# A change to a kernel

A Trainium2 kernel in Tile for eight cores. Each change is traced through the code before it is run; then its result is given, and at the end why.

## The inputs

From the reference program:

~~~python
kernel_name = 'mk_conv_preact_d2_conv_nhwc768_r2_1bedc6'
~~~

The reference program's inputs, by name, type and shape, before any split over the cores:

~~~text
x: bfloat16 [2, 48, 48, 384]
L0_conv_registers: bfloat16 [16, 384]
L0_conv_qkv_w: bfloat16 [1152, 384]
L0_conv_qkv_b: bfloat16 [1152]
L0_conv_out_w: bfloat16 [384, 384]
L0_conv_out_b: bfloat16 [384]
L1_conv_router_w: bfloat16 [4, 384]
L1_conv_router_b: bfloat16 [4]
L1_conv_fc1_w: bfloat16 [4, 96, 384]
L1_conv_fc1_b: bfloat16 [4, 96]
L1_conv_fc2_w: bfloat16 [4, 384, 96]
L1_conv_fc2_b: bfloat16 [4, 384]
~~~

## The kernel

This version passes the check below.

~~~python
import numpy as np
from concourse import mybir, bass
from concourse.libnrt import get_dma_mask_from_physical, PhysicalAddress, logical_to_physical_core_id
BF = mybir.dt.bfloat16
F32 = mybir.dt.float32
ACT = mybir.ActivationFunctionType
ALU = mybir.AluOpType
AX = mybir.AxisListType
POOL = mybir.EngineType.Pool
NPB = mybir.dt.np(BF)
NEG = -1.0e30
G = [list(range(8))]
SCALE = 1.0 / float(np.sqrt(np.float32(32.0)))
KS = [0, 7, 14, 21, 28, 35, 41]
SN = [126] * 5 + [108, 126]
HALF = [[(0, 0, 10), (1, 4, 17), (2, 11, 24), (3, 18, 24)],
        [(3, 24, 31), (4, 25, 38), (5, 32, 44), (6, 38, 48)]]
def input_shard_spec():
    return {"x": ("core_a", ("core_b", "hbm"), None, None)}
def _clip(v, lo, hi):
    return max(lo, min(hi, v))
def _consts():
    bfc = np.zeros((128, 606), np.float32)
    bfc[:, 0:128] = np.eye(128)
    for j in range(4):
        for kc in range(7):
            for kr in range(18):
                bfc[32 * j + kr, 128 + kc * 18 + kr] = 1
                bfc[32 * j + 18 + kc, 128 + kc * 18 + kr] = 1
    r = np.arange(128)
    bfc[0:96, 510:606] = np.eye(96)
    bfc[96, 510:606] = 1
    bfc[:, 254:382] = ((r[:, None] % 64) // 16 == r[None, :] // 32)
    bfc[:, 382:510] = (r[:, None] // 32 == np.arange(128)[None, :] % 64 // 16)
    fc = np.zeros((128, 144), np.float32)
    fc[:, 0:128] = (r[:, None] // 4 == r[None, :] // 4) / (2304.0 * 12)
    for a in range(4):
        fc[:, 128 + 4 * a:128 + 4 * a + a] = -1e-37
    mr = np.zeros((4, 128, 1008), np.float32)
    for p in range(4):
        A = np.full((18, 12), NEG)
        for q in range(12):
            s = _clip(12 * p + q - 3, 0, 41)
            for kr in range(18):
                if kr < 12:
                    R = 12 * p + kr
                elif kr < 15:
                    R = 12 * p - 3 + kr - 12 if p > 0 else -1
                else:
                    R = 12 * p + 12 + kr - 15 if p < 3 else -1
                if s <= R < s + 7:
                    A[kr, q] = 0
        col = 0
        for half in HALF:
            for t, a, b in half:
                for qc in range(a, b):
                    s = _clip(qc - 3, 0, 41)
                    for j in range(4):
                        mr[p, 32 * j:32 * j + 18, col:col + 12] = A
                        for i in range(7):
                            ok = s <= KS[t] + i < s + 7
                            mr[p, 32 * j + 18 + i, col:col + 12] = 0 if ok else NEG
                    col += 12
        assert col == 1008
    return bfc.astype(NPB), fc, mr.astype(NPB)
def _target(arm, r):
    node = arm.node_id_4
    ph = logical_to_physical_core_id(arm.logical - arm.logical % 8 + r, node)
    return ph, PhysicalAddress.from_phys(ph, node_id=node)
def kernel(tc, ins, outs):
    nc = tc.nc
    out = outs[0]
    xf = ins["x"][:].rearrange("b h w c -> (b h w) c")
    of = out[:].rearrange("b h w c -> (b h w) c")
    bfc_np, fc_np, mr_np = _consts()
    bfc_d = nc.inline_tensor(bfc_np, name="bfc_d")
    fc_d = nc.inline_tensor(fc_np, name="fc_d")
    mr_d = nc.inline_tensor(mr_np, name="mr_d")
    V, A, P, T, S = nc.vector, nc.scalar, nc.gpsimd, nc.tensor, nc.sync
    ET = mybir.EngineType
    with (
        tc.sbuf_pool(name="cst", bufs=1) as cst,
        tc.sbuf_pool(name="wk", bufs=1) as wk,
        tc.sbuf_pool(name="rot", bufs=2) as rot,
        tc.psum_pool(name="ps", bufs=2) as pp,
    ):
        def psS():
            return pp.tile([128, 2, 512], F32, name="pS", tag="s", bufs=2)
        def psM():
            return pp.tile([128, 512], F32, name="pM", tag="mm", bufs=2)
        def psO(tag):
            return pp.tile([128, 512], F32, name="p" + tag, tag=tag, bufs=1)
        def wide(p):
            return p[:].rearrange("p a b -> p (a b)").bitcast(BF)
        bfc = cst.tile([128, 606], BF, name="bfc")
        wn = cst.tile([128, 9, 384], BF, name="wn")
        xt = cst.tile([97, 6, 384], BF, name="xt")
        xh = cst.tile([96, 4, 384], BF, name="xh")
        brow = cst.tile([12, 128], BF, name="brow")
        rg = cst.tile([16, 384], BF, name="rg")
        fc = cst.tile([128, 144], F32, name="fc")
        mr = cst.tile([128, 1008], BF, name="mr")
        won = cst.tile([128, 3, 384], BF, name="won")
        f1n = cst.tile([128, 3, 384], BF, name="f1n")
        f2n = cst.tile([128, 3, 4, 96], BF, name="f2n")
        rw = cst.tile([4, 384], BF, name="rw")
        rb = cst.tile([1, 4], BF, name="rb")
        rb6 = cst.tile([1, 6, 4], BF, name="rb6")
        obp = cst.tile([128, 3], BF, name="obp")
        f2x = cst.tile([128, 384], BF, name="f2x")
        qw = ins["L0_conv_qkv_w"][:].rearrange("(t p) c -> p t c", p=128)
        S.dma_start(out=xt[0:96, :, :], in_=xf.rearrange("(i p) c -> p i c", p=96))
        A.dma_start(out=bfc[:], in_=bfc_d[:])
        A.dma_start(out=wn[:, 0:2, :], in_=qw[:, 0:2, :])
        A.dma_start(out=wn[:, 2:4, :], in_=qw[:, 2:4, :])
        A.preload_act_table_set("natural_log_exp_and_others")
        pid = S.partition_id()
        p4 = pid % 4
        P.dma_start(out=brow[0:9, :], in_=ins["L0_conv_qkv_b"][:].rearrange("(t p) -> t p", p=128))
        P.dma_start(out=rg[:], in_=ins["L0_conv_registers"][:])
        P.dma_start(out=fc[:], in_=fc_d[:])
        f2p = cst.tile([128, 3, 3, 128], BF, name="f2p")
        def perm_f2(ct):
            P.tensor_copy(f2p[:, ct].rearrange("p m (e r) -> p e m r", r=32), f2n[:, ct].rearrange("p e (m r) -> p e m r", r=32))
        ident = bfc[:, 0:128]
        maskL = bfc[:, 128:254]
        regm = bfc[:, 254:382]
        krm = bfc[:, 382:510]
        ident1 = bfc[0:97, 510:606]
        ones = cst.tile([128, 512], BF, name="ones")
        V.memset(ones[:], 1.0)
        half_ = cst.tile([128, 1], F32, name="mhalf")
        V.memset(half_[:], -0.5)
        def p3(ap, ct):
            return ap.rearrange("p (a t) -> p a t", t=3)[:, :, ct]
        xT = cst.tile([128, 3, 48, 18], BF, name="xT")
        bT = cst.tile([128, 9], F32, name="bT")
        b1 = cst.tile([128, 3], F32, name="b1")
        wT = cst.tile([128, 3, 1152], BF, name="wT")
        regT = cst.tile([128, 3, 16], BF, name="regT")
        woT = cst.tile([128, 3, 384], BF, name="woT")
        f1T = cst.tile([128, 3, 384], BF, name="f1T")
        f2T = cst.tile([128, 3, 384], BF, name="f2T")
        rwT = cst.tile([128, 3, 4], BF, name="rwT")
        kreg = cst.tile([128, 3, 128], BF, name="kreg")
        reg8 = cst.tile([128, 3, 8, 16], BF, name="reg8")
        vreg = cst.tile([128, 3, 128], BF, name="vreg")
        xn = cst.tile([128, 3, 48, 18], BF, name="xn")
        QT = cst.tile([128, 3, 576], BF, name="QT")
        KT = cst.tile([128, 3, 864], BF, name="KT")
        Vt = cst.tile([128, 7, 384], BF, name="Vt")
        OT = cst.tile([128, 3, 12, 48], BF, name="OT")
        x1 = cst.tile([128, 3, 12, 48], BF, name="x1")
        st1 = wk.tile([128, 3, 2], F32, name="st1")
        junk = wk.tile([128, 3, 128], F32, name="junk")
        st2 = wk.tile([128, 6, 2], F32, name="st2")
        racc = wk.tile([128, 288], F32, name="racc")
        P.memset(racc[:], 0.0)
        sqj = wk.tile([128, 288], BF, name="sqj")
        sqj2 = wk.tile([128, 288], BF, name="sqj2")
        b2 = wk.tile([128, 3], F32, name="b2")
        b2r = wk.tile([97, 384], BF, name="b2r")
        b2b = wk.tile([128, 3], BF, name="b2b")
        vb = wk.tile([128, 3], BF, name="vb")
        kcut = [0, 28, 48]
        ev1 = wk.tile([128, 8, 6], F32, name="ev1")
        halo = tc.collective(replica_groups=G, shared_outs=[xh[0:48, 0], xh[0:96, 1:3], xh[0:48, 3], ev1[:]], sems=2)
        cc1 = halo.__enter__()
        for arm in tc.SwitchCoreId([POOL], n=256):
            me = arm.logical % 8
            my = int(arm) % 128
            nxt, prv = me // 4 * 4 + (me + 1) % 4, me // 4 * 4 + (me + 3) % 4
            tot = 0
            for to, moves in ((nxt, ((xh[0:48, 0], xt[48:96, 4]), (xh[0:96, 1], xt[0:96, 5]))),
                              (prv, ((xh[0:96, 2], xt[0:96, 0]), (xh[0:48, 3], xt[0:48, 1])))):
                ph, pa = _target(arm, to)
                for dst, src in moves:
                    cc1.remote_dma(dst, src, remote_sem=cc1.sems[0], pid=pa.pnc, routing_id=pa.rid, dma_engine_mask=get_dma_mask_from_physical(my, ph))
                    tot += bin(get_dma_mask_from_physical(ph, my)).count("1")
            cc1.wait_inc(cc1.sems[0], tot, acquire=[xh[0:48, 0], xh[0:96, 1:3], xh[0:48, 3]])
        order = tc.manual_schedule(engines={ET.PE, ET.DVE, ET.Activation, ET.Pool})
        def warm(n):
            pw = psO("o")
            for _ in range(n):
                T.matmul(pw[:], lhsT=ones[:, 0:128], rhs=ones[:], start=True, stop=True)
        def gn_send(st, tagn):
            n = 3 if tagn == "1" else 6
            ev = wk.tile([128, 8, 2 * n], F32, name="ev" + tagn)
            with tc.collective(replica_groups=G, shared_outs=[ev[:]], sems=1) as cc:
                (s,) = cc.sems
                inc = cc.remote_dma_broadcast_einops(ev[:], st[:].rearrange("p a b -> p (a b)"), remote_sem=s, repeat="R p f -> S p R f")
                cc.wait_inc(s, inc, acquire=[ev[:]])
            return ev
        def gn_finish(ev, tagn):
            sm = wk.tile([128, 2], F32, name="sm" + tagn)
            V.tensor_reduce(sm[:], ev[:, bass.ds(b4, 4), :].rearrange("p r (c s) -> p s r c", s=2), axis=AX.XY, op=ALU.add)
            gp = psM()
            T.matmul(gp[:, 0:2], lhsT=fc[:, 0:128], rhs=sm[:], start=True, stop=True)
            sq = wk.tile([128, 1], F32, name="sq" + tagn)
            g2 = wk.tile([128, 1], F32, name="g2" + tagn)
            va = wk.tile([128, 1], F32, name="va" + tagn)
            if tagn == "1":
                V.tensor_scalar(g2[:], gp[:, 0:1], -1.0, None, op0=ALU.mult)
                V.tensor_tensor(sq[:], g2[:], g2[:], op=ALU.mult)
            else:
                A.activation(sq[:], gp[:, 0:1], ACT.Square)
            V.scalar_tensor_tensor(va[:], gp[:, 1:2], 1e-5, sq[:], op0=ALU.add, op1=ALU.subtract)
            if tagn != "1":
                V.tensor_scalar(g2[:], gp[:, 0:1], -1.0, None, op0=ALU.mult)
            rs = wk.tile([128, 1], F32, name="rs" + tagn)
            P.tensor_tensor(rs[:], va[:], half_[:], op=ALU.pow)
            return g2, rs
        def wtrans(dst, src, eng):
            for ct in range(3):
                pm = psM()[:].bitcast(BF)
                for t in range(3):
                    T.transpose(pm[:, 128 * t:128 * t + 128], src(t, ct), ident)
                eng(dst[:, ct, :], pm[:, 0:384])
        with order:
            vp = V.partition_id()
            b4 = V.snap((vp // 4) * 4)
            def late_loads():
                for t in (6, 7, 8):
                    V.tensor_copy(wn[0:1, t, 0:1], st1[0:1, 0, 0:1])
                A.dma_start(out=wn[:, 6:9, :], in_=qw[:, 6:9, :])
                for dst in (won[0:1, 0, 0:1], mr[0:1, 0:1], f1n[0:1, 0, 0:1]):
                    V.tensor_copy(dst, st1[0:1, 0, 0:1])
                S.dma_start(out=won[:], in_=ins["L0_conv_out_w"][:].rearrange("(t p) c -> p t c", p=128))
                S.dma_start(out=mr[:], in_=mr_d[bass.ds(p4, 1), :, :].rearrange("o p c -> (o p) c"))
                V.tensor_copy(f2n[0:1, 0, 0, 0:1], st1[0:1, 0, 0:1])
                S.dma_start(out=f1n[:], in_=ins["L1_conv_fc1_w"][:].rearrange("e h c -> (e h) c").rearrange("(t p) c -> p t c", p=128))
                for ct in range(3):
                    S.dma_start(out=f2n[:, ct], in_=ins["L1_conv_fc2_w"][:, 128 * ct:128 * ct + 128, :].rearrange("e p h -> p e h"))
                S.dma_start(out=obp[:], in_=ins["L0_conv_out_b"][:].rearrange("(p t) -> p t", t=3))
                S.dma_start(out=brow[9:12, :].rearrange("m (e r) -> m e r", r=32), in_=ins["L1_conv_fc1_b"][:].rearrange("e (m r) -> m e r", r=32))
                S.dma_start(out=rw[:], in_=ins["L1_conv_router_w"][:])
                P.memset(f2x[:], 0.0)
                S.dma_start(out=f2x[:].rearrange("(e r) c -> e r c", r=32)[:, 0, :], in_=ins["L1_conv_fc2_b"][:])
                S.dma_start(out=rb[:], in_=ins["L1_conv_router_b"][:].rearrange("(o e) -> o e", o=1))
            warm(6)
            for t in (4, 5):
                V.tensor_copy(wn[0:1, t, 0:1], xt[0:1, 0, 0:1])
            A.dma_start(out=wn[:, 4:6, :], in_=qw[:, 4:6, :])
            sums = psO("d")
            for ct in range(3):
                gr = psM()
                for i in range(6):
                    T.matmul(gr[:, 0:128], lhsT=p3(xt[0:96, i, :], ct), rhs=p3(xt[0:96, i, :], ct), start=i == 0, stop=i == 5)
                for i in range(6):
                    T.matmul(sums[:, ct:ct + 1], lhsT=p3(xt[0:96, i, :], ct), rhs=ones[0:96, 0:1], start=i == 0, stop=i == 5)
                V.scalar_tensor_tensor(junk[:, ct, :], gr[:, 0:128], 1.0, ident, op0=ALU.mult, op1=ALU.mult, accum_out=st1[:, ct, 1:2])
            V.tensor_copy(st1[:, :, 0], sums[:, 0:3])
            cc1.remote_dma_broadcast_einops(ev1[:], st1[:].rearrange("p a b -> p (a b)"), remote_sem=cc1.sems[1], repeat="R p f -> S p R f")
            cc1.wait_inc(cc1.sems[1], 16, acquire=[ev1[:]])
            halo.__exit__(None, None, None)
            late_loads()
            pxs = [wide(psS()), wide(psS())]
            px = [pxs[0][:, 0:1024], pxs[0][:, 1024:2048], pxs[1][:, 0:1024]]
            for ct in range(3):
                for i in range(6):
                    T.transpose(px[ct][:, 96 * i:96 * i + 96], p3(xt[0:96, i, :], ct), ident[0:96, 0:96])
                (V.tensor_copy if ct == 1 else A.copy)(xT[:, ct, :, 0:12].rearrange("p k r -> p r k"), px[ct][:, 0:576].rearrange("p (r k) -> p r k", k=48))
            for ct in range(3):
                pm = psM()[:].bitcast(BF)
                for t in range(4):
                    T.transpose(pm[:, 128 * t:128 * t + 128], p3(wn[:, t, :], ct), ident)
                (V.tensor_copy if ct % 2 == 0 else A.copy)(wT[:, ct, 0:512], pm[:, 0:512])
            pm = psM()[:].bitcast(BF)
            T.transpose(pm[:, 0:9], brow[0:9, :], ident[0:9, 0:9])
            for c in range(3):
                T.transpose(pm[:, 16 + 16 * c:32 + 16 * c], p3(rg[:], c), ident[0:16, 0:16])
            V.tensor_copy(bT[:], pm[:, 0:9])
            V.tensor_copy(regT[:].rearrange("p a b -> p (a b)"), pm[:, 16:64])
            for ct in range(3):
                for i, c0, n in ((0, 576, 48), (1, 624, 96), (2, 720, 96), (3, 816, 48)):
                    T.transpose(px[ct][:, c0:c0 + n], p3(xh[0:n, i, :], ct), ident[0:n, 0:n])
                (V.tensor_copy if ct == 1 else A.copy)(xT[:, ct, :, 12:18].rearrange("p k r -> p r k"), px[ct][:, 576:864].rearrange("p (r k) -> p r k", k=48))
            p45 = psM()[:].bitcast(BF)
            for c in range(3):
                for t in range(4, 6):
                    c0 = 256 * c + 128 * (t - 4)
                    T.transpose(p45[:, c0:c0 + 128], p3(wn[:, t, :], c), ident)
            V.tensor_copy(wT[:, :, 512:768], p45[:, 0:768].rearrange("p (c n) -> p c n", c=3))
            warm(1)
            g2, rs = gn_finish(ev1, "1")
            px = wide(psS())
            for ct in range(3):
                for t in range(6, 9):
                    c0 = 384 * ct + 128 * (t - 6)
                    T.transpose(px[:, c0:c0 + 128], p3(wn[:, t, :], ct), ident)
            A.copy(wT[:, :, 768:1152], px[:, 0:1152].rearrange("p (c n) -> p c n", c=3))
            V.tensor_scalar(xn[:, :, 0:28, :], xT[:, :, 0:28, :], g2[:, 0:1], rs[:, 0:1], op0=ALU.add, op1=ALU.mult)
            P.tensor_copy(reg8[:], regT[:].unsqueeze(2).to_broadcast([128, 3, 8, 16]))
            P.tensor_copy(vb[:], bT[:, 6:9])
            P.tensor_scalar(xn[:, :, 28:48, :], xT[:, :, 28:48, :], g2[:, 0:1], rs[:, 0:1], op0=ALU.add, op1=ALU.mult)
            for ct in range(3):
                perm_f2(ct)
            P.tensor_copy(rb6[:], rb[:].unsqueeze(1).to_broadcast([1, 6, 4]))
            px = wide(psS())
            for ct in range(3):
                for t in range(3):
                    c0 = 384 * ct + 128 * t
                    T.transpose(px[:, c0:c0 + 128], won[:, t, 128 * ct:128 * ct + 128], ident)
            A.copy(woT[:], px[:, 0:1152].rearrange("p (c n) -> p c n", c=3))
            pk = psO("d")
            for g in range(3):
                for ct in range(3):
                    T.matmul(pk[:, 16 * g:16 * g + 16], lhsT=wT[:, ct, 384 + 128 * g:512 + 128 * g], rhs=regT[:, ct, :], start=ct == 0, stop=ct == 2)
            def kreg_evac():
                for g in range(3):
                    V.scalar_tensor_tensor(kreg[:, g, :].rearrange("p (a b) -> p a b", b=16), pk[:, 16 * g:16 * g + 16].unsqueeze(1).to_broadcast([128, 8, 16]), bT[:, 3 + g:4 + g], krm.rearrange("p (a b) -> p a b", b=16), op0=ALU.add, op1=ALU.mult)
            warm(3)
            def early_f():
                fo, fd = psO("o")[:].bitcast(BF), psO("d")[:].bitcast(BF)
                for ct in range(3):
                    for t in range(3):
                        c0 = 384 * (ct % 2) + 128 * t
                        T.transpose((fo if ct < 2 else fd)[:, c0:c0 + 128], p3(f1n[:, t, :], ct), ident)
                for t in range(3):
                    T.transpose(fd[:, 384 + 128 * t:512 + 128 * t], f2p[:, t, 0], ident)
                for ct in range(2):
                    A.copy(f1T[:, ct, :].rearrange("p (m e r) -> p m e r", e=4, r=32), fo[:, 384 * ct:384 * ct + 384].rearrange("p (e m r) -> p m e r", e=4, r=32))
                A.copy(f1T[:, 2, :].rearrange("p (m e r) -> p m e r", e=4, r=32), fd[:, 0:384].rearrange("p (e m r) -> p m e r", e=4, r=32))
                A.copy(f2T[:, 0, :], fd[:, 384:768])
            def late_regs():
                pm = psM()
                for ct in range(3):
                    T.matmul(pm[:, 0:384], lhsT=reg8[:, ct].rearrange("p a b -> p (a b)"), rhs=wT[:, ct, 768:1152], start=ct == 0, stop=ct == 2)
                V.tensor_tensor(vreg[:], pm[:, 0:384].rearrange("p (a b) -> p a b", b=128), regm.unsqueeze(1).to_broadcast([128, 3, 128]), op=ALU.mult)
            def late_f(which, ct):
                pm = psM()[:].bitcast(BF)
                for t in range(3):
                    T.transpose(pm[:, 128 * t:128 * t + 128], p3(f1n[:, t, :], ct) if which == 1 else f2p[:, t, ct], ident)
                if which == 1:
                    V.tensor_copy(f1T[:, ct, :].rearrange("p (m e r) -> p e m r", e=4, r=32), pm[:, 0:384].rearrange("p (e m r) -> p e m r", e=4, r=32))
                else:
                    V.tensor_copy(f2T[:, ct, :], pm[:, 0:384])
            units = [(g, h) for h in range(2) for g in range(3)]
            pts, prs = {}, {}
            def proj_qk(g, h):
                pm = psM()
                for ct in range(3):
                    T.matmul(pm[:, 0:288], lhsT=wT[:, ct, 128 * g:128 * g + 128], rhs=xn[:, ct, 24 * h:24 * h + 24, 0:12], start=ct == 0, stop=ct == 2)
                V.tensor_scalar(QT[:, g, 288 * h:288 * h + 288], pm[:, 0:288], bT[:, g:g + 1], None, op0=ALU.add)
                k0, k1 = kcut[h], kcut[h + 1]
                n = (k1 - k0) * 18
                pm = psM()
                for ct in range(3):
                    T.matmul(pm[:, 0:n], lhsT=wT[:, ct, 384 + 128 * g:512 + 128 * g], rhs=xn[:, ct, k0:k1, :], start=ct == 0, stop=ct == 2)
                V.tensor_scalar(KT[:, g, k0 * 18:k1 * 18], pm[:, 0:n], bT[:, 3 + g:4 + g], None, op0=ALU.add)
            def proj_v(t):
                n = SN[t]
                pm = psM()
                for ct in range(3):
                    T.matmul(pm[0:n, 0:384], lhsT=xn[:, ct].rearrange("p k r -> p (k r)")[:, 18 * KS[t]:18 * KS[t] + n], rhs=wT[:, ct, 768:1152], start=ct == 0, stop=ct == 2)
                V.tensor_copy(Vt[0:n, t, :], pm[0:n, 0:384])
            def scores(g, h, mid=None):
                pm = psO("d")
                T.matmul(pm[:, 0:288], lhsT=kreg[:, g, :], rhs=QT[:, g, 288 * h:288 * h + 288], start=True, stop=True)
                pr_ = rot.tile([128, 288], BF, name="preg", tag="preg", bufs=2)
                A.activation(pr_[:], pm[:, 0:288], ACT.Exp, scale=SCALE)
                prs[g, h] = pr_
                pair = [psS(), psS()]
                pts[g, h] = []
                for j in range(4):
                    q = slice(32 * j, 32 * j + 32)
                    T.matmul(pair[j // 2][0:126, j % 2, 0:504], lhsT=maskL[q, :], rhs=mr[q, 504 * h:504 * h + 504], start=True, stop=False, skip_group_check=True)
                col = 0
                for t, a, b in HALF[h]:
                    n = 12 * (b - a)
                    for j in range(4):
                        q = slice(32 * j, 32 * j + 32)
                        T.matmul(pair[j // 2][0:SN[t], j % 2, col:col + n], lhsT=KT[q, g, 18 * KS[t]:18 * KS[t] + SN[t]], rhs=QT[q, g, 12 * a:12 * b], start=False, stop=True, skip_group_check=True)
                    col += n
                for pr in range(2):
                    pt = rot.tile([128, 2, 504], BF, name="pt", tag="pt", bufs=5)
                    A.activation(pt[0:126], pair[pr][0:126, :, 0:504], ACT.Exp, scale=SCALE)
                    pts[g, h].append(pt)
                    if pr == 0 and mid is not None:
                        mid()
            def pv(g, h):
                o, d = psO("o"), psO("d")
                pt, prg = pts[g, h], prs[g, h]
                for dst, isd in ((d, True), (o, False)):
                    col = 0
                    for si, (t, a, b) in enumerate(HALF[h]):
                        n = 12 * (b - a)
                        q0 = 12 * (a - 24 * h)
                        for j in range(4):
                            q = slice(32 * j, 32 * j + 32)
                            hd = 32 * (4 * g + j)
                            lhs = ones[0:SN[t], 0:32] if isd else Vt[0:SN[t], t, hd:hd + 32]
                            T.matmul(dst[q, q0:q0 + n], lhsT=lhs, rhs=pt[j // 2][0:SN[t], j % 2, col:col + n], start=si == 0, stop=False, skip_group_check=True)
                        col += n
                T.matmul(d[:, 0:288], lhsT=regm[64:128, :], rhs=prg[64:128], start=False, stop=True, skip_group_check=True)
                T.matmul(o[:, 0:288], lhsT=vreg[0:64, g, :], rhs=prg[0:64], start=False, stop=True, skip_group_check=True)
                return o, d
            def norm(g, h, od):
                o, d = od
                ld = rot.tile([128, 288], F32, name="ld", tag="ld", bufs=2)
                A.activation(ld[:], d[:, 0:288], ACT.Ln)
                rc = rot.tile([128, 288], F32, name="rc", tag="rc", bufs=2)
                A.activation(rc[:], ld[:], ACT.Exp, scale=-1.0)
                P.tensor_tensor(racc[:], racc[:], rc[:], op=ALU.add)
                V.tensor_tensor(OT[:, g, :, 24 * h:24 * h + 24].rearrange("p r k -> p k r"), o[:, 0:288].rearrange("p (k r) -> p k r", r=12), rc[:].rearrange("p (k r) -> p k r", r=12), op=ALU.mult)
            po_banks = {}
            def out_close(h, cts):
                for ct in cts:
                    pm = po_banks[h][ct]
                    V.tensor_scalar(x1[:, ct, :, 24 * h:24 * h + 24], pm.rearrange("p (r k) -> p r k", k=24), b2[:, ct:ct + 1], None, op0=ALU.add, op1=ALU.add, accum_out=sth[:, h, ct:ct + 1])
                    A.activation(sqj[:], pm, ACT.Square, bias=b2[:, ct:ct + 1], accum_out=sqh[:, h, ct:ct + 1])
            proj_qk(0, 0)
            kreg_evac()
            proj_v(0)
            proj_v(1)
            scores(0, 0)
            proj_qk(1, 0)
            proj_v(2)
            proj_v(3)
            early_f()
            late_regs()
            scores(1, 0)
            proj_qk(2, 0)
            od = pv(0, 0)
            late_f(2, 1)
            norm(0, 0, od)
            scores(2, 0)
            proj_qk(0, 1)
            proj_v(4)
            od = pv(1, 0)
            late_f(2, 2)
            norm(1, 0, od)
            scores(0, 1)
            proj_qk(1, 1)
            proj_v(5)
            od = pv(2, 0)
            proj_v(6)
            pm = psM()
            for ct in range(3):
                for g in range(3):
                    T.matmul(pm[:, ct:ct + 1], lhsT=p3(woT[:, g, :], ct), rhs=vb[:, g:g + 1], start=g == 0, stop=g == 2)
            V.tensor_tensor(b2[:], pm[:, 0:3], obp[:], op=ALU.add)
            V.tensor_copy(b2b[:], b2[:])
            norm(2, 0, od)
            scores(1, 1)
            proj_qk(2, 1)
            od = pv(0, 1)
            pm = psM()
            for ct in range(3):
                T.matmul(pm[96:97, 128 * ct:128 * ct + 128], lhsT=b2b[:, ct:ct + 1], rhs=ident, start=True, stop=True, tile_position=(0, 96))
            V.tensor_copy(b2r[96:97, :].rearrange("p (a t) -> p t a", t=3), pm[96:97, 0:384].rearrange("p (t a) -> p t a", t=3))
            P.tensor_copy(xt[96:97, 0:6, :], b2r[96:97, :].unsqueeze(1).to_broadcast([1, 6, 384]))
            for ct in range(3):
                pm = psM()
                po_banks[0] = {ct: pm[:, 0:288]}
                for g in range(3):
                    T.matmul(pm[:, 0:288], lhsT=p3(woT[:, g, :], ct), rhs=OT[:, g, :, 0:24], start=g == 0, stop=g == 2)
                xr = x1[:, ct, :, 0:24]
                V.scalar_tensor_tensor(xr, pm[:, 0:288].rearrange("p (r k) -> p r k", k=24), b2[:, ct:ct + 1], xT[:, ct, 0:24, 0:12].rearrange("p k r -> p r k"), op0=ALU.add, op1=ALU.add, accum_out=st2[:, ct, 0:1])
            norm(0, 1, od)
            scores(2, 1, mid=lambda: norm(1, 1, pv(1, 1)))
            for ct in range(3):
                V.scalar_tensor_tensor(sqj[:].rearrange("p (r k) -> p r k", k=24), x1[:, ct, :, 0:24], 1.0, x1[:, ct, :, 0:24], op0=ALU.mult, op1=ALU.mult, accum_out=st2[:, ct, 1:2])
            bank = {}
            def po(i):
                return bank[i][0:96, 0:384]
            def pre_a(i):
                T.matmul(po(i), lhsT=ident1, rhs=xt[:, i, :], start=True, stop=False)
            def pre_b(i, gs):
                for g in gs:
                    T.matmul(po(i), lhsT=OT[:, g].rearrange("p r k -> p (r k)")[:, 96 * i:96 * i + 96], rhs=woT[:, g, :], start=False, stop=False)
            def out_x(ct):
                T.matmul(pb[ct], lhsT=ident, rhs=xT[:, ct, 24:48, 0:12].rearrange("p k r -> p r k"), start=True, stop=False)
            def out_g(ct, gs):
                for g in gs:
                    T.matmul(pb[ct], lhsT=p3(woT[:, g, :], ct), rhs=OT[:, g, :, 24:48], start=False, stop=g == 2)
            pb = [psM()[:, 0:288], psM()[:, 0:288], None]
            w1 = psS()
            bank[0], bank[1] = w1[:, 0], w1[:, 1]
            for ct in (0, 1):
                out_x(ct)
                out_g(ct, [0])
            for i in (0, 1):
                pre_a(i)
                pre_b(i, [0])
            for ct in (0, 1):
                out_g(ct, [1])
            od = pv(2, 1)
            norm(2, 1, od)
            w2 = psS()
            pb[2] = w2[:, 0, 0:288]
            bank[2], bank[3] = w2[:, 1], w2[:, 0]
            out_x(2)
            out_g(2, [0, 1])
            for i in (0, 1):
                pre_b(i, [1])
            pre_a(2)
            pre_b(2, [0, 1])
            for ct in range(3):
                out_g(ct, [2])
            def x1_evac(ct):
                V.tensor_scalar(x1[:, ct, :, 24:48], pb[ct].rearrange("p (r k) -> p r k", k=24), b2[:, ct:ct + 1], None, op0=ALU.add, op1=ALU.add, accum_out=st2[:, 3 + ct, 0:1])
            def x1_sq(ct):
                A.activation(sqj2[:], pb[ct], ACT.Square, bias=b2[:, ct:ct + 1], accum_out=st2[:, 3 + ct, 1:2])
            x1_evac(0)
            x1_sq(1)
            A.activation(x1[:, 1, :, 24:48], pb[1].rearrange("p (r k) -> p r k", k=24), ACT.Identity, bias=b2[:, 1:2], accum_out=st2[:, 4, 0:1])
            x1_sq(0)
            x1_evac(2)
            V.scalar_tensor_tensor(sqj[:].rearrange("p (r k) -> p r k", k=24), x1[:, 2, :, 24:48], 1.0, x1[:, 2, :, 24:48], op0=ALU.mult, op1=ALU.mult, accum_out=st2[:, 5, 1:2])
            A.preload_act_table_set("gelu_and_others")
            ev2 = gn_send(st2, "2")
            for i in (0, 1, 2):
                pre_b(i, [2])
            pm = psM()[:].bitcast(BF)
            for ct in range(3):
                T.transpose(pm[:, 4 * ct:4 * ct + 4], p3(rw[:], ct), ident[0:4, 0:4])
            T.transpose(pm[:, 16:28], brow[0:12, :], ident[0:12, 0:12])
            V.tensor_copy(rwT[:].rearrange("p a b -> p (a b)"), pm[:, 0:12])
            V.tensor_copy(b1[:], pm[:, 25:28])
            bank[4] = psO("o")
            for i in (4,):
                pre_a(i)
                pre_b(i, [0, 1, 2])
            lg = psO("d")
            def warmd(n):
                for _ in range(n):
                    T.matmul(lg[:, 0:512], lhsT=ones[:, 0:128], rhs=ones[:], start=True, stop=True, skip_group_check=True)
            warmd(2)
            g22, rs2 = gn_finish(ev2, "2")
            pre_a(3)
            pre_b(3, [0, 1, 2])
            warmd(2)
            T.matmul(lg[0:96, 0:24], lhsT=ones[0:1, 0:96], rhs=rb6[:].rearrange("p a b -> p (a b)"), start=True, stop=False, skip_group_check=True)
            xn2 = cst.tile([128, 3, 576], BF, name="xn2")
            x1f = x1[:].rearrange("p c r k -> p c (r k)")
            nb = wk.tile([128, 1], F32, name="nb")
            P.tensor_tensor(nb[:], g22[:], rs2[:], op=ALU.mult)
            for k in range(2):
                cs = slice(192 * k, 192 * k + 192)
                V.tensor_scalar(xn2[:, :, cs], x1f[:, :, cs], g22[:, 0:1], rs2[:, 0:1], op0=ALU.add, op1=ALU.mult)
            A.activation(xn2[:, :, 384:576], x1f[:, :, 384:576], ACT.Identity, bias=nb[:], scale=rs2[:])
            for i in range(6):
                for ct in range(3):
                    T.matmul(lg[0:96, 4 * i:4 * i + 4], lhsT=xn2[:, ct, 96 * i:96 * i + 96], rhs=rwT[:, ct, :], start=False, stop=ct == 2, skip_group_check=True)
            l3 = lg[0:96, 0:24].rearrange("p (a b) -> p a b", b=4)
            B44 = [96, 6, 4, 4]
            mx = wk.tile([96, 6], F32, name="mx")
            V.tensor_reduce(mx[:], l3, axis=AX.X, op=ALU.max)
            l3s = wk.tile([96, 6, 4], F32, name="l3s")
            V.tensor_copy(l3s[:], l3)
            Ls = wk.tile([96, 6, 4], F32, name="Ls")
            V.tensor_tensor(Ls[:], l3, mx[:].unsqueeze(2).to_broadcast([96, 6, 4]), op=ALU.subtract)
            df = wk.tile(B44, F32, name="df")
            V.tensor_tensor(df[:], l3s[:].unsqueeze(2).to_broadcast(B44), l3s[:].unsqueeze(3).to_broadcast(B44), op=ALU.subtract)
            th = wk.tile([96, 6, 4], F32, name="th")
            A.activation(th[:], Ls[:], ACT.Tanh, scale=0.5)
            gt = wk.tile(B44, F32, name="gt")
            V.tensor_tensor(gt[:], df[:], fc[0:96, 128:144].rearrange("p (a b) -> p a b", b=4).unsqueeze(1).to_broadcast(B44), op=ALU.is_gt)
            rk = wk.tile([96, 6, 4], F32, name="rk")
            V.tensor_reduce(rk[:], gt[:], axis=AX.X, op=ALU.add)
            om = wk.tile([96, 6, 4], F32, name="om")
            V.tensor_scalar(om[:], th[:], -1.0, 1.0, op0=ALU.mult, op1=ALU.add)
            sp = wk.tile([96, 6, 4], F32, name="sp")
            V.tensor_scalar(sp[:], rk[:], 1.5, 1e-8, op0=ALU.is_lt, op1=ALU.add)
            orc = wk.tile([96, 6, 4], F32, name="orc")
            V.reciprocal(orc[:], om[:])
            E = wk.tile([96, 6, 4], F32, name="E")
            V.scalar_tensor_tensor(E[:], th[:], 1.0, orc[:], op0=ALU.add, op1=ALU.mult)
            ep = wk.tile([96, 6, 4], F32, name="ep")
            V.tensor_tensor(ep[:], sp[:], E[:], op=ALU.mult)
            es = wk.tile([96, 6, 4], F32, name="es")
            V.scalar_tensor_tensor(es[:], rk[:], 1.5, E[:], op0=ALU.is_lt, op1=ALU.mult)
            den = wk.tile([96, 6], F32, name="den")
            V.tensor_reduce(den[:], ep[:], axis=AX.X, op=ALU.add)
            rden = wk.tile([96, 6], F32, name="rden")
            V.reciprocal(rden[:], den[:])
            cbw = wk.tile([96, 6, 4, 32], BF, name="cbw")
            hid = cst.tile([128, 3, 576], BF, name="hid")
            hw = cst.tile([128, 3, 576], BF, name="hw")
            ws = cst.tile([128, 576], BF, name="ws")
            def fc1(k, ms):
                cs = slice(288 * k, 288 * k + 288)
                for m in ms:
                    pm = psM()
                    for ct in range(3):
                        T.matmul(pm[:, 0:288], lhsT=f1T[:, ct, 128 * m:128 * m + 128], rhs=xn2[:, ct, cs], start=ct == 0, stop=ct == 2)
                    A.activation(hid[:, m, cs], pm[:, 0:288], ACT.Gelu, bias=b1[:, m:m + 1])
            CH = [(i, i + 1) for i in range(6)]
            NCH = len(CH)
            recv = [wk.tile([96, 8, b - a, 384], BF, name=f"recv{k}") for k, (a, b) in enumerate(CH)]
            def wexp(i0, i1):
                if i1 == i0 + 1:
                    V.tensor_scalar(cbw[:, i0], es[:, i0, :].unsqueeze(2).to_broadcast([96, 4, 32]), rden[:, i0:i1], None, op0=ALU.mult)
                else:
                    sh = [96, i1 - i0, 4, 32]
                    V.tensor_tensor(cbw[:, i0:i1], es[:, i0:i1, :].unsqueeze(3).to_broadcast(sh), rden[:, i0:i1].unsqueeze(2).unsqueeze(3).to_broadcast(sh), op=ALU.mult)
            wps = {}
            def wmm(i0, i1):
                pm = psM()
                for i in range(i0, i1):
                    wps[i] = pm[:, 96 * (i - i0):96 * (i - i0) + 96]
                    T.matmul(wps[i], lhsT=cbw[:, i].rearrange("p e r -> p (e r)"), rhs=ident[0:96, 0:96], start=True, stop=True)
                return pm[:, 0:96 * (i1 - i0)]
            def mulp(i):
                cs = slice(96 * i, 96 * i + 96)
                V.tensor_tensor(hw[:, :, cs], hid[:, :, cs], wps[i].unsqueeze(1).to_broadcast([128, 3, 96]), op=ALU.mult)
            def mul(i0, i1):
                cs = slice(96 * i0, 96 * i1)
                V.tensor_tensor(hw[:, :, cs], hid[:, :, cs], ws[:, cs].unsqueeze(1).to_broadcast([128, 3, 96 * (i1 - i0)]), op=ALU.mult)
            def fin(i):
                ts = slice(96 * i, 96 * i + 96)
                for m in range(3):
                    T.matmul(po(i), lhsT=hw[:, m, ts], rhs=f2T[:, m, :], start=False, stop=False)
                T.matmul(po(i), lhsT=ws[:, ts], rhs=f2x[:], start=False, stop=True)
            def evac(i, eng):
                for k, (a, b) in enumerate(CH):
                    if a <= i < b:
                        eng(recv[k][:, 0, i - a, :], po(i))
            fc1(0, [0, 1, 2])
            fc1(1, [0, 1])
            wexp(0, 1)
            w = wmm(0, 1)
            bank[5] = psO("d")
            pre_a(5)
            pre_b(5, [0, 1, 2])
            wexp(1, 3)
            mulp(0)
            A.copy(ws[:, 0:96], w)
            w = wmm(1, 3)
            V.tensor_copy(ws[:, 96:288], w)
            fin(0)
            evac(0, A.copy)
            mul(1, 3)
            fc1(1, [2])
            wexp(3, 6)
            fin(1)
            evac(1, A.copy)
            w = wmm(3, 6)
            V.tensor_copy(ws[:, 288:576], w)
            fin(2)
            mul(3, 4)
            evac(2, A.copy)
            fin(3)
            mul(4, 6)
            evac(3, V.tensor_copy)
            fin(4)
            evac(4, A.copy)
            fin(5)
            evac(5, V.tensor_copy)
        with tc.collective(replica_groups=G, shared_outs=[r[:, 1:8] for r in recv], sems=NCH) as cc:
            for arm in tc.SwitchCoreId([POOL], n=256):
                me = arm.logical % 8
                my = int(arm) % 128
                if me:
                    ph, pa = _target(arm, 0)
                    mask = get_dma_mask_from_physical(my, ph)
                    for k in range(NCH):
                        cc.remote_dma(recv[k][:, me], recv[k][:, 0], remote_sem=cc.sems[k], pid=pa.pnc, routing_id=pa.rid, dma_engine_mask=mask)
                else:
                    cc.wait_entry_barrier(synchronizes=[])
                    tot = sum(bin(get_dma_mask_from_physical(_target(arm, r)[0], my)).count("1") for r in range(1, 8))
                    for k in range(NCH):
                        cc.wait_inc(cc.sems[k], tot, acquire=[recv[k][:, 1:8]])
        gp_ = nc.partition_id()
        with tc.If(gp_ == 0):
            for k, (a, b) in enumerate(CH):
                for own in ([0, 1] if k == 0 else []):
                    S.dma_start(out=of[96 * own:96 * own + 96, :], in_=recv[own][:, 0, 0])
                for u in range(b - a):
                    def dst(r0, r1):
                        return of.rearrange("(r i p) c -> i p r c", i=6, p=96)[a + u, :, r0:r1, :]
                    S.dma_start(out=dst(1 if k < 2 else 0, 8), in_=recv[k][:, 1 if k < 2 else 0:, u])
~~~

## The check

Each version is built for the chip and then run in the instruction-level simulator with its race detector on. The run must end, and the outputs must be finite and agree with the reference within bounds. A version can fail by a data race, a semaphore race, a deadlock, NaN or inf, wrong values, a read of memory that it has not written, or a refusal by the build. The simulator fills memory that was never written with NaN and refuses most reads of bytes that still belong to an earlier tile. Tile gives a tile its slot at its first write; tiles of one tag take their slots in the order in which the code first writes them, while other ready work may be reordered; a deadlock over slots is found when the kernel is built.

## Change 1, to the kernel above

~~~diff
--- before.py
+++ after.py
@@ -45,9 +45,9 @@
                 if kr < 12:
                     R = 12 * p + kr
                 elif kr < 15:
-                    R = 12 * p - 3 + kr - 12 if p > 0 else -1
+                    R = 12 * p + 12 + kr - 12 if p < 3 else -1
                 else:
-                    R = 12 * p + 12 + kr - 15 if p < 3 else -1
+                    R = 12 * p - 3 + kr - 15 if p > 0 else -1
                 if s <= R < s + 7:
                     A[kr, q] = 0
         col = 0
@@ -110,10 +110,10 @@
         f2x = cst.tile([128, 384], BF, name="f2x")
         qw = ins["L0_conv_qkv_w"][:].rearrange("(t p) c -> p t c", p=128)
         S.dma_start(out=xt[0:96, :, :], in_=xf.rearrange("(i p) c -> p i c", p=96))
+        A.preload_act_table_set("natural_log_exp_and_others")
         A.dma_start(out=bfc[:], in_=bfc_d[:])
         A.dma_start(out=wn[:, 0:2, :], in_=qw[:, 0:2, :])
         A.dma_start(out=wn[:, 2:4, :], in_=qw[:, 2:4, :])
-        A.preload_act_table_set("natural_log_exp_and_others")
         pid = S.partition_id()
         p4 = pid % 4
         P.dma_start(out=brow[0:9, :], in_=ins["L0_conv_qkv_b"][:].rearrange("(t p) -> t p", p=128))
@@ -152,7 +152,7 @@
         OT = cst.tile([128, 3, 12, 48], BF, name="OT")
         x1 = cst.tile([128, 3, 12, 48], BF, name="x1")
         st1 = wk.tile([128, 3, 2], F32, name="st1")
-        junk = wk.tile([128, 3, 128], F32, name="junk")
+        xsq = wk.tile([96, 6, 384], BF, name="xsq")
         st2 = wk.tile([128, 6, 2], F32, name="st2")
         racc = wk.tile([128, 288], F32, name="racc")
         P.memset(racc[:], 0.0)
@@ -164,20 +164,18 @@
         vb = wk.tile([128, 3], BF, name="vb")
         kcut = [0, 28, 48]
         ev1 = wk.tile([128, 8, 6], F32, name="ev1")
-        halo = tc.collective(replica_groups=G, shared_outs=[xh[0:48, 0], xh[0:96, 1:3], xh[0:48, 3], ev1[:]], sems=2)
+        halo = tc.collective(replica_groups=G, shared_outs=[xh[:], ev1[:]], sems=2)
         cc1 = halo.__enter__()
         for arm in tc.SwitchCoreId([POOL], n=256):
             me = arm.logical % 8
             my = int(arm) % 128
             nxt, prv = me // 4 * 4 + (me + 1) % 4, me // 4 * 4 + (me + 3) % 4
             tot = 0
-            for to, moves in ((nxt, ((xh[0:48, 0], xt[48:96, 4]), (xh[0:96, 1], xt[0:96, 5]))),
-                              (prv, ((xh[0:96, 2], xt[0:96, 0]), (xh[0:48, 3], xt[0:48, 1])))):
+            for to, j, k in ((nxt, 0, 4), (prv, 2, 0)):
                 ph, pa = _target(arm, to)
-                for dst, src in moves:
-                    cc1.remote_dma(dst, src, remote_sem=cc1.sems[0], pid=pa.pnc, routing_id=pa.rid, dma_engine_mask=get_dma_mask_from_physical(my, ph))
-                    tot += bin(get_dma_mask_from_physical(ph, my)).count("1")
-            cc1.wait_inc(cc1.sems[0], tot, acquire=[xh[0:48, 0], xh[0:96, 1:3], xh[0:48, 3]])
+                cc1.remote_dma(xh[:, j:j + 2], xt[0:96, k:k + 2], remote_sem=cc1.sems[0], pid=pa.pnc, routing_id=pa.rid, dma_engine_mask=get_dma_mask_from_physical(my, ph))
+                tot += bin(get_dma_mask_from_physical(ph, my)).count("1")
+            cc1.wait_inc(cc1.sems[0], tot, acquire=[xh[:]])
         order = tc.manual_schedule(engines={ET.PE, ET.DVE, ET.Activation, ET.Pool})
         def warm(n):
             pw = psO("o")
@@ -220,14 +218,13 @@
             vp = V.partition_id()
             b4 = V.snap((vp // 4) * 4)
             def late_loads():
-                for t in (6, 7, 8):
-                    V.tensor_copy(wn[0:1, t, 0:1], st1[0:1, 0, 0:1])
-                A.dma_start(out=wn[:, 6:9, :], in_=qw[:, 6:9, :])
+                P.tensor_copy(wn[0:1, 6:9, 0:1], st1[0:1, :, 0:1])
+                S.dma_start(out=wn[:, 6:9, :], in_=qw[:, 6:9, :])
                 for dst in (won[0:1, 0, 0:1], mr[0:1, 0:1], f1n[0:1, 0, 0:1]):
-                    V.tensor_copy(dst, st1[0:1, 0, 0:1])
+                    P.tensor_copy(dst, st1[0:1, 0, 0:1])
+                P.tensor_copy(f2n[0:1, :, 0, 0:1], st1[0:1, :, 0:1])
                 S.dma_start(out=won[:], in_=ins["L0_conv_out_w"][:].rearrange("(t p) c -> p t c", p=128))
                 S.dma_start(out=mr[:], in_=mr_d[bass.ds(p4, 1), :, :].rearrange("o p c -> (o p) c"))
-                V.tensor_copy(f2n[0:1, 0, 0, 0:1], st1[0:1, 0, 0:1])
                 S.dma_start(out=f1n[:], in_=ins["L1_conv_fc1_w"][:].rearrange("e h c -> (e h) c").rearrange("(t p) c -> p t c", p=128))
                 for ct in range(3):
                     S.dma_start(out=f2n[:, ct], in_=ins["L1_conv_fc2_w"][:, 128 * ct:128 * ct + 128, :].rearrange("e p h -> p e h"))
@@ -238,24 +235,24 @@
                 S.dma_start(out=f2x[:].rearrange("(e r) c -> e r c", r=32)[:, 0, :], in_=ins["L1_conv_fc2_b"][:])
                 S.dma_start(out=rb[:], in_=ins["L1_conv_router_b"][:].rearrange("(o e) -> o e", o=1))
             warm(6)
-            for t in (4, 5):
-                V.tensor_copy(wn[0:1, t, 0:1], xt[0:1, 0, 0:1])
-            A.dma_start(out=wn[:, 4:6, :], in_=qw[:, 4:6, :])
+            V.tensor_copy(wn[0:1, 4:6, 0:1], xt[0:1, 0:2, 0:1])
+            S.dma_start(out=wn[:, 4:6, :], in_=qw[:, 4:6, :])
+            A.activation(xsq[:, 0:3], xt[0:96, 0:3], ACT.Square)
+            V.tensor_tensor(xsq[:, 3:6], xt[0:96, 3:6], xt[0:96, 3:6], op=ALU.mult)
             sums = psO("d")
             for ct in range(3):
-                gr = psM()
                 for i in range(6):
-                    T.matmul(gr[:, 0:128], lhsT=p3(xt[0:96, i, :], ct), rhs=p3(xt[0:96, i, :], ct), start=i == 0, stop=i == 5)
-                for i in range(6):
-                    T.matmul(sums[:, ct:ct + 1], lhsT=p3(xt[0:96, i, :], ct), rhs=ones[0:96, 0:1], start=i == 0, stop=i == 5)
-                V.scalar_tensor_tensor(junk[:, ct, :], gr[:, 0:128], 1.0, ident, op0=ALU.mult, op1=ALU.mult, accum_out=st1[:, ct, 1:2])
-            V.tensor_copy(st1[:, :, 0], sums[:, 0:3])
+                    T.matmul(sums[:, 2 * ct:2 * ct + 1], lhsT=p3(xt[0:96, i, :], ct), rhs=ones[0:96, 0:1], start=i == 0, stop=i == 5)
+            warm(2)
+            for ct in range(3):
+                for i in (3, 4, 5, 0, 1, 2):
+                    T.matmul(sums[:, 2 * ct + 1:2 * ct + 2], lhsT=p3(xsq[:, i, :], ct), rhs=ones[0:96, 0:1], start=i == 3, stop=i == 2)
+            V.tensor_copy(st1[:].rearrange("p a b -> p (a b)"), sums[:, 0:6])
             cc1.remote_dma_broadcast_einops(ev1[:], st1[:].rearrange("p a b -> p (a b)"), remote_sem=cc1.sems[1], repeat="R p f -> S p R f")
             cc1.wait_inc(cc1.sems[1], 16, acquire=[ev1[:]])
             halo.__exit__(None, None, None)
             late_loads()
-            pxs = [wide(psS()), wide(psS())]
-            px = [pxs[0][:, 0:1024], pxs[0][:, 1024:2048], pxs[1][:, 0:1024]]
+            px = [wide(psS()), wide(psS()), psO("o")[:].bitcast(BF)]
             for ct in range(3):
                 for i in range(6):
                     T.transpose(px[ct][:, 96 * i:96 * i + 96], p3(xt[0:96, i, :], ct), ident[0:96, 0:96])
@@ -272,8 +269,8 @@
             V.tensor_copy(bT[:], pm[:, 0:9])
             V.tensor_copy(regT[:].rearrange("p a b -> p (a b)"), pm[:, 16:64])
             for ct in range(3):
-                for i, c0, n in ((0, 576, 48), (1, 624, 96), (2, 720, 96), (3, 816, 48)):
-                    T.transpose(px[ct][:, c0:c0 + n], p3(xh[0:n, i, :], ct), ident[0:n, 0:n])
+                for i, c0, q0, q1 in ((0, 704, 32, 64), (0, 736, 64, 96), (2, 576, 0, 96), (3, 672, 0, 48), (1, 768, 0, 96)):
+                    T.transpose(px[ct][:, c0:c0 + q1 - q0], p3(xh[q0:q1, i, :], ct), ident[q0:q1, q0:q1])
                 (V.tensor_copy if ct == 1 else A.copy)(xT[:, ct, :, 12:18].rearrange("p k r -> p r k"), px[ct][:, 576:864].rearrange("p (r k) -> p r k", k=48))
             p45 = psM()[:].bitcast(BF)
             for c in range(3):
~~~

### Trace

1. Hunks in order.
 - `_consts`: mask rows kr 12..14 now mean the next core's rows, and kr 15..17 the previous core's.
 - `preload_act_table_set` moves ahead of three ScalarE-queue DMAs.
 - `junk` becomes `xsq` [96, 6, 384] bf16.
 - Halo: four remote moves become two of [96, 2, 384]; `xh[:]` is now shared and acquired whole; `tot` changes on `sems[0]`.
 - `late_loads`: dummy writes move to `P`, and the `wn[:, 6:9]` load moves to `S`.
 - Statistics: the Gram matmuls go; squares go into `xsq`; `sums` grows to 6 columns; `warm(2)` is added.
 - `px[2]` moves from the second "s" tile to tag "o".
 - Halo transposes use slices 32:64 and 64:96 of `xh`.

2. Halo contents. Tile i of `xt` holds image rows 2i and 2i+1, 48 columns each. The move `(nxt, 0, 4)` puts the sender's rows 8..11 in `xh[:, 0:2]`. The move `(prv, 2, 0)` puts its rows 0..3 in `xh[:, 2:4]`. Together they write all 96 x 4 x 384 elements, so no byte of `xh` stays unwritten when transposed.

3. Semaphore 0. Each core sends one DMA to `nxt` and one to `prv`, hence receives one from each. `tot` adds popcount of `get_dma_mask_from_physical(ph, my)` once per neighbour, matching two arrivals. `sems[1]` still waits for 16 from the broadcast. No increment is unaccounted for.

4. Column map after the transposes. Rows of 48 sit at 576, 624, 672, 720, 768, 816 for kr 12..17.
 - `(0, 704, 32, 64)` fills 704..735 and `(0, 736, 64, 96)` fills 736..767. Token 48 of `xh[:, 0]`, the start of previous row 9, lands at 704+16 = 720, which is kr 15.
 - `(2, 576, 0, 96)` fills kr 12 and 13. `(3, 672, 0, 48)` fills 672..719, covering the stray row 8 tail at 704..719.
 - `(1, 768, 0, 96)` fills kr 16 and 17.
 The mask gives `12 * p + 12 + kr - 12` and `12 * p - 3 + kr - 15`, the same assignment. For p = 0 or 3 the wrapped rows get R = -1 and are masked. Values agree if the writes land as issued.

5. Is the overwrite of 704..719 ordered? Both writers are on `T` and `manual_schedule` includes PE. The Trainium skill's TensorE page says matmuls start and complete in program order, so the later write wins. The bank itself is a separate question.

6. Operand legality of the new slices. Starts 32 and 64 with 32 rows are legal row positions, and `ident[32:64, 32:64]` is a 32 x 32 identity on the same partitions as its data. Each output is [128, 32] bf16 at an even element with an even count, so the pairwise two-byte writes land in place.

7. Are the first two transposes safe in one bank? `xh[32:64, 0]` uses row tile 32 and `xh[64:96, 0]` uses row tile 64, both with 32-row operands and 128 output partitions. Outputs start at byte 1408 and byte 1472 of `px[ct]`. One bank is 2048 bytes, so both are in the same bank, all four quadrants. They are adjacent on the PE queue, with no wait or full-height matmul between them. Disjoint row groups run concurrently, with starts about 4 ns apart. The Trainium skill's PSUM page says that different row tiles may not access one PSUM bank at once and that software must synchronise them. It measures error 1004 at four or more fp32 columns per matmul; 32 bf16 columns are 16 words. Tile orders two TensorE instructions by queue only, which does not cover this pair.

8. Does another line separate them? The inner loop issues them consecutively for each ct, three times. `(2, 576, 0, 96)` spans the row groups but comes after the pair. The original slices 0:48 and 0:96 all began at row 0 and overlapped, so this pairing did not exist. In `scores`, row tile j always writes its own bank, `pair[j // 2][..., j % 2, ...]`, so that code offers no precedent. The conflict stands.

9. `sums` groups. Columns 0, 2, 4 each run i = 0..5 to completion. Then columns 1, 3, 5 run (3, 4, 5, 0, 1, 2) with `start=i == 3` and `stop=i == 2`. A new `start` clears the bank's bits, not its data, and no second group is open. Flattened `st1` order (ct, s) matches columns 2ct + s.

10. `xsq`: ScalarE writes tiles 0..2 and VectorE tiles 3..5 before the matmuls read them. bf16 rounding of squares averages out over 27648 values per group, and accumulation is fp32 in PSUM. The space change is +3072 bytes per partition, which is small.

11. Tag "o". The tile of `warm(2)` is finished before `px[2]`'s first write. `px[2]` lives until its halo copy by `A.copy`; the next "o" tile is `warm(1)`, issued after it. 864 bf16 columns fit the 1024 of one bank. Tag "s" has exactly two live tiles, `px[0]` and `px[1]`. No slot cycle appears.

12. `late_loads` on `P`. The copies `[1, 3, 1]` match in shape and touch SBUF only. They follow the `sems[1]` wait on the Pool queue, but that needs only broadcasts already issued, so they cause delay without a cycle. Each DMA onto the same tile follows its dummy write through Tile's tracking. The `wn[0:1, 4:6]` copy likewise precedes its `S` load.

13. Weighing. Data layout, counts, slots and gates all close. The remaining fault is step 7: row tiles 32 and 64 writing one PSUM bank with nothing ordering them, present for every ct. Whether the detector models concurrency between row tiles is the uncertainty; if it does not, the values agree. The forecast is a PSUM bank conflict at the halo transposes.

Verdict before the run: it fails with a data race (chance of passing: 42 in 100).

### Result

The version failed with a data race.

~~~text
concourse.bass_interp.WorkerRaceCondition: Worker process crashed during simulation: 4 (exit code 1)
Worker 4 raised bass_rust.PsumBankConflict: PSUM bank conflict (core 3): PE WRITE(pS_1015) and the earlier PE WRITE(pS_1015) both use PSUM bank 2, partitions 0-31, and nothing orders them: the earlier instruction is PE instruction #158 and engine PE is only synchronized with PE instructions through #140. PSUM collision: two Tensor Engine matmuls from different row tiles (stationary operands at SBUF partitions 32 and 64, tiling mode 32x128) write the same PSUM bank quadrant (partitions 0-127 and 0-127) without ordering. The PE array runs different row tiles of one tiling mode concurrently; on t [cut]
Prior Instruction I-1064 :  PE Matmult out=[dt.bfloat16@pS_1015_set+704:[[2048, 128], [1, 32]]] in=[dt.bfloat16@bfc_106_set+19424:[[606, 32], [1, 32]], dt.bfloat16@xh_109_set+49152:[[1536, 32], [3, 128]]] start_tensor_calc=True stop_tensor_calc=True is_transpose=True tile_size=(32, 128) tile_position=(32, 0) ldweights=False  layer=timed_kernel
Current Instruction I-1065 :  PE Matmult out=[dt.bfloat16@pS_1015_set+736:[[2048, 128], [1, 32]]] in=[dt.bfloat16@bfc_106_set+38848:[[606, 32], [1, 32]], dt.bfloat16@xh_109_set+98304:[[1536, 32], [3, 128]]] start_tensor_calc=True stop_tensor_calc=True is_transpose=True tile_size=(32, 128) tile_position=(64, 0) ldweights=False  layer=timed_kernel
Prior Instruction Traceback:
File "kernel.py", line 273, in kernel
T.transpose(px[ct][:, c0:c0 + q1 - q0], p3(xh[q0:q1, i, :], ct), ident[q0:q1, q0:q1])
Current Instruction Traceback:
File "kernel.py", line 273, in kernel
T.tra
~~~

## Trying a fix

Step 7 found this fault. PE instructions I-1064 and I-1065, at columns 704 and 736 of `pS_1015`, are its row tiles 32 and 64 in PSUM bank 2. One 96-row transpose of `xh[:, 0]` to 672 removes both; the message is cut.

~~~diff
--- before.py
+++ after.py
@@ -270,5 +270,5 @@
             V.tensor_copy(regT[:].rearrange("p a b -> p (a b)"), pm[:, 16:64])
             for ct in range(3):
-                for i, c0, q0, q1 in ((0, 704, 32, 64), (0, 736, 64, 96), (2, 576, 0, 96), (3, 672, 0, 48), (1, 768, 0, 96)):
+                for i, c0, q0, q1 in ((0, 672, 0, 96), (2, 576, 0, 96), (3, 672, 0, 48), (1, 768, 0, 96)):
                     T.transpose(px[ct][:, c0:c0 + q1 - q0], p3(xh[q0:q1, i, :], ct), ident[q0:q1, q0:q1])
                 (V.tensor_copy if ct == 1 else A.copy)(xT[:, ct, :, 12:18].rearrange("p k r -> p r k"), px[ct][:, 576:864].rearrange("p (r k) -> p r k", k=48))
~~~

Every halo transpose now starts at partition 0, as in the passing kernel, so no two disjoint row tiles meet in a bank. Row 9 still lands at 720..767. Row 8 fills 672..719, which the later `(3, 672, 0, 48)` overwrites in PE order. The new risk is that wider overwrite; a fault in the statistics or late loads could also have been hidden. Both look small. Chance of passing: 88 in 100.

The patched version passed the check.

The pass confirms that the single 96-row transpose clears the conflict for all three values of `ct` and keeps the outputs within bounds; the patched version was not run on a chip. The patch cures the fault and adds no wait. It gives up only the two narrow slices and rewrites 672..719. The two-move halo and the mask order stay. The passing run tests the other hunks together, not one by one.

## Why change 1 failed

The Trainium skill's PSUM page decides the case: different row tiles may not access one PSUM bank at the same time, and software has to synchronise them. Before the change, the halo transposes took `xh[0:n, i, :]`, all from row 0, so neighbouring ones shared array rows and could not run side by side.

A chip would probably be harmed: the page measured error 1004 from four fp32 columns for such TensorE writes, and each write here spans 16 words. These bf16 transposes on a chip: not run.

The trace in hindsight. The forecast of a PSUM bank conflict was right, and steps 7 and 8 decided it.

Step 12 has a false reason: "They follow the `sems[1]` wait on the Pool queue". `cc1.wait_inc` without `block_collective=True` executes nothing on Pool; it holds later uses of `ev1[:]`. The `P` copies read `st1` and write `wn`, `won`, `mr`, `f1n` and `f2n`, so this wait does not hold them. The conclusion of no cycle agrees with the patched version, which ran to its end.

Step 13's doubt, whether the detector models concurrency between row tiles, is settled: it does. The patched version showed no second fault.

To carry over. When TensorE transposes or matmuls take operands in disjoint row tiles of one tiling mode, check that no two of them write the same PSUM bank and quadrant with nothing but queue order between them, because queue order does not keep such row tiles apart.
